# Transformer block with windowed attention, gated scan, MLP and routed experts

A Trainium2 kernel in raw Bass, and a series of changes to it. Each change is traced through the code, then its result is given.

The kernel walks four sequences of 512 tokens through windowed attention, a gated scan and a dense MLP, while 39 expert tiles of 128 routed rows are worked on in steps placed between the parts of each sequence. PE fills PSUM banks such as `GA`, `GB`, `GC` and the two `S` banks, Scalar and Vector empty them into SBUF, Pool prepares weights and moves rows by indirect DMA, and the sync queue loads and stores. The helper `sequences` gives the engines that call it the same order: `lead` for the first sequence, twelve steps in each middle one, and the remaining tiles in the last. No engine is ordered against another except by counted semaphores, some of them raised in advance with `sem_inc` so that the first use of a buffer does not block.

## The inputs

The reference program's inputs, by name, type and shape:

~~~text
L0_attn_x: float32 [4, 512, 128]
L0_attn_ln1_g: float32 [128]
L0_attn_ln1_b: float32 [128]
L0_attn_ln2_g: float32 [128]
L0_attn_ln2_b: float32 [128]
L0_attn_W_qkv: float32 [128, 384]
L0_attn_W_O: float32 [128, 128]
L0_attn_b_O: float32 [128]
L0_attn_W_ug: float32 [128, 256]
L0_attn_b_ug: float32 [256]
L0_attn_B_w: float32 [128, 128]
L0_attn_A: float32 [128]
L0_attn_C_w: float32 [128, 128]
L0_attn_mlp_W1: float32 [128, 512]
L0_attn_mlp_b1: float32 [512]
L0_attn_mlp_W2: float32 [512, 128]
L0_attn_mlp_b2: float32 [128]
L0_ffn_router_ln_w: float32 [128]
L0_ffn_router_ln_b: float32 [128]
L0_ffn_router_w: float32 [128, 8]
L0_ffn_router_b: float32 [8]
L0_ffn_exp_ln_w: float32 [8, 128]
L0_ffn_exp_ln_b: float32 [8, 128]
L0_ffn_w1: float32 [8, 128, 512]
L0_ffn_b1: float32 [8, 512]
L0_ffn_w2: float32 [8, 512, 128]
L0_ffn_b2: float32 [8, 128]
L0_ffn_out_ln_w: float32 [128]
L0_ffn_out_ln_b: float32 [128]
~~~

## The kernel

This version passes the check below. Parts that the changes do not touch are left out, as marked.

~~~python
from contextlib import ExitStack
import numpy as np
import concourse.bass as bass
from concourse import mybir
ALU = mybir.AluOpType
ACT = mybir.ActivationFunctionType
F32 = mybir.dt.float32
BF16 = mybir.dt.bfloat16
I32 = mybir.dt.int32
U32 = mybir.dt.uint32
AX_X = mybir.AxisListType.X
P = 128
D = 128
NB, SEQ = 4, 512
T = NB * SEQ // P
TB = SEQ // P
H, DH = 16, 8
HG = 4
W = 32
NBLK = SEQ // W
NCH = NBLK // 2
E, FF, K = 8, 512, 2
FC = FF // P
NT = (NB * SEQ * K) // P + E - 1
MB = NB * SEQ // P
EPS = 1e-5
NEG = -1e30
C_ID = 0
C_TRI = C_ID + P
C_HEAD = C_TRI + P
C_BLK = C_HEAD + H
C_MASK = C_BLK + W
C_RESET = C_MASK + 4 * W
C_IE = C_RESET + E * T
C_J = C_IE + E
C_TI = C_J + MB
C_SEL = C_TI + NT
C_ONE = C_SEL + 1
C_ID0 = C_ONE + E
C_PAD = C_ID0 + K * T
C_N = C_PAD + NT
V_G1, V_B1, V_G2, V_B2, V_BU, V_A, V_RW, V_RB = range(8)
V_M1 = 8
V_N = V_M1 + FC
K_W1 = 0
K_W2 = K_W1 + FF
K_EW = K_W2 + FC * D
K_EB = K_EW + 1
K_B1 = K_EB + 1
K_B2 = K_B1 + FC
K_N = K_B2 + D
R_G, R_O, R_M2, R_OB = 0, D, 2 * D, 3 * D
R_N = 4 * D
QR = 32
RP = 3 * QR
RING = 6
STEPS = 12
LEAD = 9
DR = D + 1
MAGIC = 0x5F3759DF
def constants():
    c = np.zeros((P, C_N), np.float32)
    p = np.arange(P)
    c[:, C_ID:C_ID + P] = np.eye(P)
    c[:, C_TRI:C_TRI + P] = p[:, None] < p[None, :]
    c[:, C_HEAD:C_HEAD + H] = p[:, None] // DH == np.arange(H)[None, :]
    c[:, C_BLK:C_BLK + W] = p[:, None] // W == np.arange(W)[None, :] // DH
    q, k = p[:, None] % W, np.arange(2 * W)[None, :]
    band = (k > q) & (k <= q + W)
    c[:, C_MASK:C_MASK + 2 * W] = np.where(band & (k >= W), 0.0, NEG)
    c[:, C_MASK + 2 * W:C_MASK + 4 * W] = np.where(band, 0.0, NEG)
    c[:, C_RESET:C_RESET + E * T] = np.arange(E * T)[None, :] % T != 0
    c[:, C_IE:C_IE + E] = np.arange(E)
    c[:, C_J:C_J + MB] = np.arange(MB) * P
    c[:, C_TI:C_TI + NT] = np.arange(NT)
    c[:, C_ONE:C_ONE + E] = 1.0
    c[:, C_SEL] = p % QR == 0
    for n in range(K * T):
        c[:, C_ID0 + n] = n * P + p
    for n in range(NT):
        c[:, C_PAD + n] = (K * T + n) * P + p
    return c
def program(nc, x_d, const_d, vec_d, row_d, wqkv_d, wo_d, wug_d, bw_d, cw_d, m1_d, m2_d,
            rw_d, rb_d, pk_d, ow_d, out_d):
    xs_d = nc.dram_tensor("sorted_rows", (NT * P, DR), F32).ap()
    es_d = nc.dram_tensor("expert_rows", ((K * T + NT) * P, D), F32).ap()
    mm = nc.tensor.matmul
    ctx = ExitStack()
    with ctx:
        def sb(name, shape, dt=F32):
            return ctx.enter_context(nc.sbuf_tensor(name, shape, dt))
        def bank(name):
            return ctx.enter_context(nc.psum_tensor(name, [P, 512], F32))
        def sem(name):
            return ctx.enter_context(nc.semaphore(name))
# ... lines 96 to 113 left out
        ones = sb("ones", [P, P])
        half = sb("half", [P, T // 2])
        ident = const[:, C_ID:C_ID + P]
        x = sb("x", [P, T, D])
        xn = sb("xn", [P, T, D])
        xrow = sb("xrow", [P, T, DR])
        xhat = xrow[:, :, 0:D]
# ... lines 121 to 131 left out
        texp = sb("texp", [1, NT], I32)
        xa = sb("xa", [P, SEQ])
        qT = sb("qT", [P, SEQ])
        kT = sb("kT", [P, SEQ])
        kx = sb("kx", [P, 4, HG, W + SEQ])
        vx = sb("vx", [P, NBLK, D])
        vT = sb("vT", [P, SEQ])
        drive = sb("drive", [P, SEQ])
        states = sb("states", [P, SEQ])
        gate = sb("gate", [P, SEQ])
        smax = sb("smax", [P, 2, 8])
        sc = sb("sc", [P, 2, 512])
        pr = sb("pr", [P, 2, 512])
        xrT = pr
        pT = sb("pT", [P, NBLK, HG, 2, W])
        rden = sb("rden", [P, SEQ])
        oT = sb("oT", [P, SEQ])
        yS = sb("yS", [P, SEQ])
        mix = sb("mix", [P, 3, SEQ])
        x2 = sb("x2", [P, SEQ])
        spare = sb("spare", [P, 1])
        st2 = sb("st2", [P, TB, 6])
        ln2 = sb("ln2", [P, 8, TB])
        hh = sb("hh", [P, SEQ])
        hT = sb("hT", [P, SEQ])
        gT = sb("gT", [P, FC, SEQ])
        rowf = sc[0:RP, 0, 0:R_N]
        ET = E * T
        early = gT[:, :, :].rearrange("p c n -> p (c n)")
        logit = early[:, 0:ET].rearrange("p (t e) -> p t e", e=E)
        top = early[:, ET:2 * ET].rearrange("p (t e) -> p t e", e=8)
# ... lines 163 to 181 left out
        GA, GB, GC = bank("GA"), bank("GB"), bank("GC")
        S = [bank("S0"), bank("S1")]
        OV, XT, EO = bank("OV"), bank("XT"), bank("EO")
        XT4 = [GA, GB, S[0], S[1]]
        x_in = [sem(f"x_in{b}") for b in range(NB)]
        w_in = sem("w_in")
        wm_in = sem("wm_in")
        wo_in = sem("wo_in")
        xs_zero = sem("xs_zero")
        zero_set = sem("zero_set")
        rw_set = sem("rw_set")
        pool_ids = sem("pool_ids")
        row_ids = sem("row_ids")
        scattered = [sem("scattered0"), sem("scattered1")]
        row_in = [sem(f"row_in{n}") for n in range(RING)]
        pk_in = [sem(f"pk_in{n}") for n in range(RING)]
        row_out = [sem(f"row_out{n}") for n in range(RING)]
        gathered = [sem(f"gathered{b}") for b in range(NB)]
        texp_ready = sem("texp_ready")
        stored = sem("stored")
        pool_const = sem("pool_const")
        xa_ready = sem("xa_ready")
        dve = sem("dve_chain")
        comb_chain = sem("comb_chain")
        pool_setup = sem("pool_setup")
        xh_ready = sem("xh_ready")
        pe_xT = sem("pe_xT")
        act_xT = sem("act_xT")
        act_xn = sem("act_xn")
        nmr_ready = sem("nmr_ready")
        norm1 = sem("norm1")
        act_weigh = sem("act_weigh")
        act_warm = sem("act_warm")
# ... lines 215 to 228 left out
        act_q, act_k, act_kx, act_drive, act_gate = sem("act_q"), sem("act_k"), sem("act_kx"), sem("act_drive"), sem("act_gate")
        act_exp, act_y, act_hT, act_gelu = sem("act_exp"), sem("act_y"), sem("act_hT"), sem("act_gelu")
        dve_kx, dve_vx, dve_scan, dve_max = sem("dve_kx"), sem("dve_vx"), sem("dve_scan"), sem("dve_max")
        dve_sub, dve_pT, dve_rden, dve_oT = sem("dve_sub"), sem("dve_pT"), sem("dve_rden"), sem("dve_oT")
        dve_attn, dve_h, dve_acc = sem("dve_attn"), sem("dve_h"), sem("dve_acc")
        var_ready, rstd_ready = sem("var_ready"), sem("rstd_ready")
        pe_xeT, act_xeT, pe_he, act_he, pe_eo, dve_eo = (
            sem("pe_xeT"), sem("act_xeT"), sem("pe_he"), sem("act_he"), sem("pe_eo"), sem("dve_eo"))
# ... lines 237 to 239 left out
        def tok3(ap):
            return ap.rearrange("p (t d) -> p t d", d=D)
        def chain(eng, count):
            def link(ins):
                count[0] += 1
                ins.then_inc(dve, 1)
                eng.wait_ge(dve, count[0])
            return link
        def after(t, k):
            return t[0], t[1] + k
        def tile(t):
            return t[0] * RING + t[1]
        def turn_of(t):
            return t[0] + t[1] // RING
        def exists(t):
            return not isinstance(t[0], int) or 0 <= tile(t) < NT
        def need(eng, semaphore, value):
            if not isinstance(value, int) or value > 0:
                eng.wait_ge(semaphore, value)
        def spread(b):
            heads = [(m, g) for m in range(4) for g in range(HG)]
            n = 6 if isinstance(b, int) and b == 0 else 10
            return heads[:n], heads[n:]
        def sequences(eng, attend, step, start=lambda n: None, end=lambda n: None, unroll=False):
            first = LEAD - 2
            drain = NT - first - (NB - 2) * STEPS
            def lead(n):
                start(n)
                late = n - (STEPS - 2)
                if late >= 0:
                    for s in range(late, late + 1 if n < STEPS - 1 else LEAD):
                        step((0, s - 2))
            attend(0, lead)
            if unroll:
                for b in range(1, NB - 1):
                    attend(b, lambda n: step((0, (b - 1) * STEPS + first + n)))
            else:
                with eng.Fori(1, NB - 1) as b:
                    attend(b, lambda n: step(((b - 1) * (STEPS // RING), first + n)))
            def last(n):
                if n < drain:
                    step((0, NT - drain + n))
                end(n)
            attend(NB - 1, last)
        @block.sync
        def _(sp):
            for b in range(NB):
                sp.dma_start(x[:, b * TB:(b + 1) * TB, :], x_d[b].rearrange("(t p) d -> p t d", p=P)
                             ).then_inc(x_in[b], 16)
            for dst, src in ((const[:, :], const_d), (vec[:, :], vec_d), (rw[:, 0:E], rw_d),
# ... lines 290 to 299 left out
            def load_packet(t):
                u = t[1] % RING
                need(sp, dve_eo, tile(t) - RING + 1)
                e = sp.value_load(texp[0:1, bass.ds(tile(t), 1)], min_val=0, max_val=E - 1)
                sp.dma_start(pk[:, u * K_N:(u + 1) * K_N], pk_d[bass.ds(e, 1)].rearrange("a p n -> p (a n)")
                             ).then_inc(pk_in[u], 16)
            def load_rows(t):
                u = t[1] % RING
                need(sp, pe_xeT, tile(t) - RING + 1)
                need(sp, pool_ids, tile(t) - RING + 1)
                sp.dma_start(xg[:, u, :], xs_d[bass.ds(tile(t) * P, P), :]).then_inc(row_in[u], 16)
            sp.wait_ge(xs_zero, 16)
            sp.wait_ge(texp_ready, 1)
# ... lines 313 to 328 left out
            for b in range(NB):
                for k in range(K):
                    sp.dma_start(rowsk[:, k, b * TB:(b + 1) * TB, :],
                                 es_d[bass.ds((k * T + b * TB) * P, TB * P), :].rearrange(
                                     "(t p) d -> p t d", p=P)).then_inc(gathered[b], 16)
            def put(tiles):
                sp.dma_start(out_d.rearrange("b (t p) d -> p (b t) d", p=P)[:, tiles, :], comb[:, tiles, :]
                             ).then_inc(stored, 16)
            for b in range(2, NB):
                sp.wait_ge(out_ready, b - 1)
                put(slice(b * TB, b * TB + TB))
            sp.wait_ge(out0_ready, 1)
            put(slice(0, T // 2))
            sp.wait_ge(stored, 16 * (NB - 1))
        @block.gpsimd
        def _(pool):
            pool.memset(rw[:, E:W], 0.0).then_inc(rw_set, 1)
            pool.memset(half[:, :], -0.5).then_inc(pool_const, 1)
            pool.memset(ones[:, :], 1.0).then_inc(pool_const, 1)
            pool.memset(kx[:, :, :, 0:W], 0.0).then_inc(pool_const, 1)
# ... lines 349 to 353 left out
            pool.wait_ge(wm_in, 64)
            pool.tensor_tensor(wdrive[:, :], bw[:, :], wug[:, 0:D], ALU.add).then_inc(pool_setup, 1)
            pool.tensor_copy(wv[:, :].rearrange("p (m g d) -> p m g d", m=4, g=HG),
                             wqkv[:, 2 * D:3 * D].rearrange("p (g m d) -> p m g d", g=HG, m=4)
                             ).then_inc(pool_setup, 1)
            pool.tensor_copy(identb[:, :], ident).then_inc(pool_setup, 1)
            pool.tensor_copy(maskb[:, :], const[:, C_MASK:C_MASK + 4 * W]).then_inc(pool_setup, 1)
            pool.tensor_tensor(sel0[:, :], ones[0:RP, :], const[0:RP, C_SEL:C_SEL + 1].to_broadcast([RP, P]),
                               ALU.mult).then_inc(pool_setup, 1)
            pool.tensor_tensor(rowf[:, R_M2:R_M2 + D], rowf[:, R_M2:R_M2 + D], rowf[:, R_OB:R_OB + D], ALU.add
                               ).then_inc(pool_setup, 1)
            pool.wait_ge(pool_setup, 6)
            pool.tensor_copy(rowp[:, :], rowf).then_inc(pool_setup, 1)
            pool.wait_ge(pool_setup, 7)
            pool.tensor_tensor(rowf, rowf, rowp[:, :], ALU.subtract).then_inc(pool_setup, 1)
            pool.wait_ge(pool_setup, 8)
            pool.tensor_copy(rowp[QR:2 * QR, :], rowf[QR:2 * QR]).then_inc(pool_setup, 1)
            pool.wait_ge(pool_setup, 9)
            pool.tensor_copy(rowp[2 * QR:RP, :], rowf[2 * QR:RP]).then_inc(pool_setup, 1)
            pool.wait_ge(pool_setup, 10)
            pool.tensor_tensor(rowf[2 * QR:RP], rowf[2 * QR:RP], rowp[2 * QR:RP, :], ALU.subtract
                               ).then_inc(pool_setup, 1)
            pool.wait_ge(pool_setup, 11)
            pool.tensor_copy(rowp[2 * QR:RP, :], rowf[2 * QR:RP]).then_inc(pool_setup, 1)
            pool.wait_ge(pool_setup, 12)
            for k in range(K):
                for h in range(2):
                    first = h * T // 2
                    if k:
                        pool.wait_ge(scattered[h], 16 * T // 2)
                    pool.tensor_copy(xrow[:, first:first + T // 2, D:DR].rearrange("p t d -> p (t d)").bitcast(I32),
                                     const[:, C_ID0 + k * T + first:C_ID0 + k * T + first + T // 2]
                                     ).then_inc(row_ids, 1)
                    pool.wait_ge(row_ids, 2 * k + h + 1)
                    if k == 0 and h == 0:
                        pool.wait_ge(slots_ready, 1)
                        pool.wait_ge(xs_zero, 16)
                        pool.wait_ge(xh_ready, NB)
                    for t in range(first, first + T // 2):
                        pool.indirect_dma_start(xs_d, bass.IndirectOffsetOnAxis(ap=sloti[:, k, t:t + 1], axis=0),
                                                xrow[:, t, :], None).then_inc(scattered[h], 16)
            def attend(b, beside):
                for n in range(6):
                    beside(n)
                pool.wait_ge(var_ready, b + 1)
                pool.tensor_tensor(ln2[:, 4, :], ln2[:, 3, :], half[:, 0:TB], ALU.pow).then_inc(rstd_ready, 1)
                for n in range(6, STEPS):
                    beside(n)
            def take_ids(t):
                u = t[1] % RING
                pool.wait_ge(row_in[u], 16 * turn_of(t) + 16)
                need(pool, row_out[u], 16 * turn_of(t))
                pool.tensor_copy(ids[:, u:u + 1], xg[:, u, D:DR].bitcast(I32)).then_inc(pool_ids, 1)
            def scatter(t):
                u = t[1] % RING
                pool.wait_ge(dve_eo, tile(t) + 1)
                pool.wait_ge(pool_ids, tile(t) + 1)
                pool.indirect_dma_start(es_d, bass.IndirectOffsetOnAxis(ap=ids[:, u:u + 1], axis=0),
                                        eo[:, u, :], None).then_inc(row_out[u], 16)
            def step(t):
                for part, k in ((take_ids, 2), (scatter, 0)):
                    if exists(after(t, k)):
                        part(after(t, k))
            sequences(pool, attend, step, unroll=True)
            def norm3(h):
                pool.wait_ge(var3_ready, h + 1)
                pool.tensor_tensor(rstd3[:, h * T // 2:(h + 1) * T // 2], ln3[:, 3, :], half[:, :], ALU.pow
                                   ).then_inc(rstd3_ready, 1)
            norm3(0)
# ... lines 423 to 429 left out
        def _(act):
            def norm(tiles):
                for t in tiles:
                    ins = act.activation(xn[:, t, :], x[:, t, :], ACT.Identity, scale=lnt[:, 5, t:t + 1],
                                         bias=lnt[:, 10, t:t + 1])
                ins.then_inc(norm1, 1)
            act.wait_ge(nmr_ready, 1)
            norm(range(T // 4))
            act.wait_ge(w_in, 64)
            def first_norm(b):
                act.activation(xa[:, :] if b == 0 else xn1T[:, b * SEQ:(b + 1) * SEQ], XT4[b][:, :], ACT.Identity,
                               scale=vec[:, V_G1:V_G1 + 1], bias=vec[:, V_B1:V_B1 + 1]
                               ).then_inc(xa_ready if b == 0 else act_xn, 1)
            for b in range(NB):
                act.wait_ge(pe_xT, b + 1)
                if b >= 2:
                    act.wait_ge(pe_logit, b - 1)
                act.activation(xrT[:, b % 2, :], XT4[b][:, :], ACT.Identity,
                               scale=vec[:, V_RW:V_RW + 1], bias=vec[:, V_RB:V_RB + 1]).then_inc(act_xT, 1)
                if b == 0:
                    first_norm(0)
            for b in range(1, NB):
                first_norm(b)
            norm(range(T // 4, T // 2))
            def start(n):
                if n == 4:
                    norm(range(T // 2, T))
                if n == 1:
                    act.wait_ge(diff_ready, 1)
                    act.activation(gw[:, 2, :], gw[:, 3, :], ACT.Exp).then_inc(diff_exp, 1)
            def warm(function, n):
                need(act, act_warm, n)
                act.activation(spare[:, :], const[:, C_ONE:C_ONE + 1], function).then_inc(act_warm, 1)
            act.sem_inc(act_gelu, FC)
            act.sem_inc(act_y, 1)
            act.wait_ge(pool_const, 3)
            def attend(b, beside):
                act.wait_ge(pe_q, b + 1)
                act.activation(qT[:, :], GA[:, :], ACT.Identity, scale=float(DH) ** -0.5).then_inc(act_q, 1)
                act.wait_ge(pe_k, b + 1)
                act.wait_ge(dve_kx, b + 1)
                need(act, act_kx, b)
                act.activation(kT[:, :], GB[:, :], ACT.Identity).then_inc(act_k, 1)
                beside(0)
                act.wait_ge(pe_drive, b + 1)
                act.wait_ge(dve_scan, b + 1)
                act.activation(drive[:, :], GC[:, :], ACT.Identity, bias=vec[:, V_BU:V_BU + 1]).then_inc(act_drive, 1)
                act.wait_ge(act_k, b + 1)
                act.wait_ge(pe_scores, NCH * b + NCH)
                mine = spread(b)[1]
                for i, (m, g) in enumerate(mine):
                    ins = act.activation(kx[:, m, g, W:], kT[:, :], ACT.Identity,
                                         scale=const[:, C_HEAD + 4 * g + m:C_HEAD + 4 * g + m + 1])
                    if i == len(mine) - 3:
                        beside(1)
                ins.then_inc(act_kx, 1)
                act.wait_ge(pe_gate, b + 2)
                act.activation(gate[:, :], GB[:, :], ACT.Tanh, scale=0.5).then_inc(act_gate, 1)
                beside(2)
                beside(3)
                warm(ACT.Exp, 2 * b)
                for c in range(NCH):
                    act.wait_ge(dve_sub, NCH * b + c + 3)
                    act.wait_ge(dve_pT, NCH * b + c + 1)
                    act.activation(pr[:, c % 2, :], sc[:, c % 2, :], ACT.Exp).then_inc(act_exp, 1)
                act.wait_ge(pe_y, b + 1)
                act.activation(yS[:, :], GA[:, :], ACT.Identity).then_inc(act_y, 1)
                warm(ACT.Gelu, 2 * b + 1)
                for n in range(4, 9):
                    beside(n)
                act.wait_ge(pe_hT, b + 1)
                act.activation(hT[:, :], GB[:, :], ACT.Identity, scale=vec[:, V_G2:V_G2 + 1],
                               bias=vec[:, V_B2:V_B2 + 1]).then_inc(act_hT, 1)
                beside(9)
                act.wait_ge(pe_mlp2, b + 1)
                for c in range(FC):
                    act.wait_ge(pe_mlp1, FC * b + c + 1)
                    act.activation(gT[:, c, :], [GA, GB, GC, GA][c][:, :], ACT.Gelu,
                                   bias=vec[:, V_M1 + c:V_M1 + c + 1]).then_inc(act_gelu, 1)
                for n in range(10, STEPS):
                    beside(n)
            def gelu(t):
                u, i = t[1] % 2, tile(t)
                act.wait_ge(pe_he, i + 1)
                need(act, pe_eo, i - 1)
                b1 = (t[1] % RING) * K_N + K_B1
                for c in range(FC):
                    ins = act.activation(heT[:, u, c * P:(c + 1) * P], S[u][:, c * P:(c + 1) * P], ACT.Gelu,
                                         bias=pk[:, b1 + c:b1 + c + 1])
                ins.then_inc(act_he, 1)
            def rows_T(t):
                i, u, w = tile(t), t[1] % 2, (t[1] % RING) * K_N
                act.wait_ge(pe_xeT, i + 1)
                act.wait_ge(pk_in[t[1] % RING], 16 * turn_of(t) + 16)
                need(act, pe_he, i - 1)
                act.activation(xeT[:, u, :], XT[:, 0:P], ACT.Identity, scale=pk[:, w + K_EW:w + K_EW + 1],
                               bias=pk[:, w + K_EB:w + K_EB + 1]).then_inc(act_xeT, 1)
            def step(t):
                for part, k in ((rows_T, 2), (gelu, 1)):
                    if exists(after(t, k)):
                        part(after(t, k))
# ... lines 531 to 544 left out
        def _(pe):
            pe.wait_ge(w_in, 64)
            pe.wait_ge(rw_set, 1)
            def turn(b):
                pe.wait_ge(xh_ready, b + 1)
                for t in range(TB):
                    last = nc.tensor.transpose(XT4[b][:, t * P:(t + 1) * P],
                                               xhat[:, b * TB + t, :], ident)
                last.then_inc(pe_xT, 1)
            def route(b):
                pe.wait_ge(act_xT, b + 1)
                for q in range(4):
                    last = mm(GC[q * W:(q + 1) * W, b * P:(b + 1) * P], rw[:, :],
                              xrT[:, b % 2, :].rearrange("p (t q j) -> p t q j", q=4, j=W)[:, :, q, :],
                              start=True, stop=True)
                last.then_inc(pe_logit, 1)
# ... lines 561 to 563 left out
                    turn(b + 1)
                route(b)
            def start(n):
                if n == 0:
                    pe.wait_ge(picks_ready, 1)
                    pe.wait_ge(pool_const, 3)
                    mm(XT[:, 0:ET], const[:, C_TRI:C_TRI + P], picks, start=True, stop=True)
                    mm(EO[:, 0:ET], ones[:, :], picks, start=True, stop=True).then_inc(pe_rank, 1)
            pe.sem_inc(pe_scores, NCH)
            pe.sem_inc(pe_gate, 1)
            pe.sem_inc(pe_pv, 1)
            pe.sem_inc(pe_mlp2, 1)
            pe.wait_ge(pool_setup, 5)
            pe.wait_ge(act_xn, 1)
            pe.wait_ge(logit_read, 1)
            def bias_row(out, at):
                mm(out, sel0[:, :], rowp[:, at:at + D].unsqueeze(1).to_broadcast([RP, TB, D]),
                   start=True, stop=False, skip_group_check=True)
            def sums(out, h):
                q, k = slice(h * SEQ // 2, (h + 1) * SEQ // 2), slice(h * NBLK // 2, (h + 1) * NBLK // 2)
                for s in range(2):
                    for g in range(HG):
                        last = mm(out[g * W:(g + 1) * W, q], const[:, C_BLK:C_BLK + W], pT[:, k, g, s, :],
                                  start=(s == 0), stop=(s == 1), skip_group_check=True)
                last.then_inc(pe_den, 1)
            def per_tile(out, lhs, rhs, h=None):
                for t in range(TB) if h is None else range(h * TB // 2, (h + 1) * TB // 2):
                    last = mm(out[:, t * P:(t + 1) * P], lhs[:, t * P:(t + 1) * P], rhs, start=False,
                              stop=(t == TB - 1), skip_group_check=True)
                return last
            def pv(kb, first):
                n = 2 if kb + 1 < NBLK else 1
                lo = pT[:, kb, 0, 1, :]
                for g in range(HG):
                    rhs = bass.AP(lo.tensor, lo.offset + g * 2 * W, [list(lo.ap[0]), [HG * 2 * W - W, n], [1, W]])
                    last = mm(OV[g * W:(g + 1) * W, kb * W:(kb + n) * W], vx[:, kb, g * W:(g + 1) * W], rhs,
                              start=first, stop=(kb == NBLK - 1), skip_group_check=True)
                return last
            def attend(b, beside):
                pe.wait_ge(xa_ready, b + 1)
                pe.wait_ge(act_gelu, FC * b + 4)
                mm(GA[:, :], wqkv[:, 0:D], xa[:, :], start=True, stop=True).then_inc(pe_q, 1)
                mm(GB[:, :], wqkv[:, D:2 * D], xa[:, :], start=True, stop=True).then_inc(pe_k, 1)
                beside(0)
                mm(GC[:, :], wdrive[:, :], xa[:, :], start=True, stop=True).then_inc(pe_drive, 1)
                pe.wait_ge(act_q, b + 1)
                mm(GA[:, :], wv[:, :], xa[:, :], start=True, stop=True).then_inc(pe_v, 1)
                pe.wait_ge(act_k, b + 1)
                pe.wait_ge(pool_setup, 12)
                bias_row(GB[:, :], R_G)
                per_tile(GB, xa, wug[:, D:2 * D]).then_inc(pe_gate, 1)
                for n in range(1, 4):
                    beside(n)
                pe.wait_ge(dve_kx, b + 2)
                pe.wait_ge(act_kx, b + 1)
                if isinstance(b, int) and b == 0:
                    pe.wait_ge(act_xn, NB - 1)
                    pe.wait_ge(wo_in, 16 * 5)
                else:
                    pe.wait_ge(act_he, min(NT, (b - 1) * STEPS + LEAD - 2 + 5) if isinstance(b, int) else
                               (b - 1) * STEPS + LEAD - 2 + 5)
                for c in range(NCH + 3):
                    if c < NCH:
                        pe.wait_ge(dve_sub, NCH * b + c + 1)
                        m0 = maskb[:, 0:4 * W].rearrange("p (a k) -> p a k", a=2).unsqueeze(2).to_broadcast([P, 2, HG, 2 * W]) \
                            if c == 0 else maskb[:, 2 * W:4 * W].unsqueeze(1).to_broadcast([P, 2 * HG, 2 * W])
                        mm(S[c % 2][:, :], identb[:, :], m0, start=True, stop=False, skip_group_check=True)
                        for k in range(2):
# ... lines 632 to 637 left out
                    if c == 3:
                        pe.wait_ge(dve_scan, b + 2)
                        pe.wait_ge(dve_vx, b + 1)
                        for t in range(TB):
                            last = mm(GA[:, t * P:(t + 1) * P], states[:, t * P:(t + 1) * P], cw[:, :],
                                      start=True, stop=True)
# ... lines 644 to 674 left out
                for c in range(FC):
                    if c == 0:
                        pe.wait_ge(act_y, b + 2)
                    if c == 2:
                        pe.wait_ge(dve_attn, b + 1)
# ... lines 680 to 693 left out
            def rows_T(t):
                i, u = tile(t), t[1] % RING
                pe.wait_ge(row_in[u], 16 * turn_of(t) + 16)
                need(pe, act_xeT, i)
                nc.tensor.transpose(XT[:, 0:P], xg[:, u, 0:D], ident).then_inc(pe_xeT, 1)
            def layer1(t):
                i, u, w = tile(t), t[1] % 2, (t[1] % RING) * K_N + K_W1
                pe.wait_ge(act_xeT, i + 1)
                pe.wait_ge(pk_in[t[1] % RING], 16 * turn_of(t) + 16)
                need(pe, act_he, i - 1)
                for c in range(FC):
                    last = mm(S[u][:, c * P:(c + 1) * P], pk[:, w + c * P:w + (c + 1) * P], xeT[:, u, :],
                              start=True, stop=True)
                last.then_inc(pe_he, 1)
            def layer2(t):
                i, u, w = tile(t), t[1] % 2, (t[1] % RING) * K_N + K_W2
                pe.wait_ge(act_he, i + 1)
                need(pe, dve_eo, i)
                for c in range(FC):
                    last = mm(EO[:, 0:P], heT[:, u, c * P:(c + 1) * P], pk[:, w + c * P:w + (c + 1) * P],
                              start=(c == 0), stop=(c == FC - 1))
                last.then_inc(pe_eo, 1)
            def step(t):
                for part, k in ((rows_T, 2), (layer1, 1), (layer2, 0)):
                    if exists(after(t, k)):
                        part(after(t, k))
            sequences(pe, attend, step, start=start)
        @block.vector
        def _(v):
# ... lines 723 to 725 left out
            def moments(stats, out, done=dve):
                me, ve, mo, vo = (stats[:, :, n] for n in (1, 2, 4, 5))
                tt(out[:, 0, :], me, mo, ALU.add).then_inc(done, 1)
                tt(out[:, 1, :], me, mo, ALU.subtract).then_inc(done, 1)
                tt(out[:, 2, :], ve, vo, ALU.add).then_inc(done, 1)
                return 3
# ... lines 732 to 759 left out
            count[0] += 1
            stt(lnt[:, 10, :], lnt[:, 0, :], -1.0, lnt[:, 5, :], ALU.mult, ALU.mult).then_inc(nmr_ready, 1)
            v.wait_ge(dve, count[0])
            for b in range(NB):
# ... lines 764 to 801 left out
                ins = tt(slotf[:, k, :, :], pick[:, k, :, :], base[:, :].rearrange("p (e t) -> p e t", e=E), ALU.mult)
            link(ins)
            for k in range(K):
                ins = v.tensor_reduce(slots[:, k, :], slotf[:, k, :, :].rearrange("p e t -> p t e"), AX_X, ALU.add)
            link(ins)
            v.tensor_copy(sloti[:, :, :], slots[:, :, :]).then_inc(slots_ready, 1)
            link(tt(tcmp[:, :, :], const[0:1, C_TI:C_TI + NT].unsqueeze(2).to_broadcast([1, NT, E]),
                    blocks[0:1, 1, :].unsqueeze(1).to_broadcast([1, NT, E]), ALU.is_ge))
            link(v.tensor_reduce(texpf[:, 0, :], tcmp[:, :, :], AX_X, ALU.add))
            link(ts(texpf[:, 1, :], texpf[:, 0, :], float(E - 1), None, ALU.min))
            v.tensor_copy(texp[:, :], texpf[:, 1, :]).then_inc(texp_ready, 1)
            def start(n):
                if n == 4:
                    v.wait_ge(diff_exp, 1)
                    ts(gw[:, 3, :], gw[:, 2, :], 1.0, None, ALU.add).then_inc(gates, 1)
                    v.wait_ge(gates, 1)
                    v.reciprocal(gw[:, 0, :], gw[:, 3, :]).then_inc(gates, 1)
                    v.wait_ge(gates, 2)
                    tt(gw[:, 1, :], gw[:, 2, :], gw[:, 0, :], ALU.mult).then_inc(gates, 1)
            CH = 12
            k0 = count[0]
            def attend(b, beside):
                n = [0]
                def link1(ins):
                    n[0] += 1
                    ins.then_inc(dve, 1)
                    v.wait_ge(dve, b * CH + k0 + n[0])
                v.wait_ge(act_k, b + 1)
                v.wait_ge(pe_scores, NCH * b + NCH)
                beside(0)
                for i, (m, g) in enumerate(spread(b)[0]):
                    if i == 8:
                        beside(1)
                    ins = ts(kx[:, m, g, W:], kT[:, :], const[:, C_HEAD + 4 * g + m:C_HEAD + 4 * g + m + 1],
                             None, ALU.mult)
                ins.then_inc(dve_kx, 1)
                beside(2)
                v.wait_ge(pe_pv, b + 1)
                v.wait_ge(pe_v, b + 1)
                link1(v.transpose(vT[:, :], GA[:, :]))
                tt(vx[:, :, :].rearrange("p k (g m d) -> p (k g) m d", g=HG, m=4),
                   vT[:, :].rearrange("p (n d) -> p n d", d=DH).unsqueeze(2).to_broadcast([P, NBLK * HG, 4, DH]),
                   const[:, C_BLK:C_BLK + W].rearrange("p (m d) -> p m d", m=4).unsqueeze(1).to_broadcast(
                       [P, NBLK * HG, 4, DH]), ALU.mult).then_inc(dve_vx, 1)
                beside(3)
                v.wait_ge(act_drive, b + 1)
                v.tensor_tensor_scan(states[:, :], vec[:, V_A:V_A + 1].to_broadcast([P, SEQ]), drive[:, :], 0.0,
                                     ALU.mult, ALU.add).then_inc(dve_scan, 1)
                for c in range(NCH + 1):
# ... lines 851 to 862 left out
                        v.wait_ge(act_exp, NCH * b + i + 1)
                        v.transpose(pT[:, 2 * i:2 * i + 2, :, :, :].rearrange("p a g s q -> p (a g s q)"),
                                    pr[:, i % 2, :]).then_inc(dve_pT, 1)
                for h in range(2):
                    q = slice(h * SEQ // 2, (h + 1) * SEQ // 2)
                    v.wait_ge(pe_den, 2 * b + h + 1)
                    v.reciprocal(rden[:, q], [GC, GB][h][:, q]).then_inc(dve_rden, 1)
                    v.wait_ge(dve_rden, 2 * b + h + 1)
                    v.wait_ge(pe_pv, b + 2)
                    tt(oT[:, q], OV[:, q], rden[:, q], ALU.mult).then_inc(dve_oT, 1)
                beside(4)
                v.wait_ge(act_y, b + 2)
                v.wait_ge(norm1, 3)
                link1(tt(mix[:, 0, :], yS[:, :], xn[:, bass.ds(b * TB, TB), :].rearrange("p t d -> p (t d)"), ALU.add))
                v.wait_ge(pe_attn, b + 1)
                tt(mix[:, 1, :], GC[:, :], yS[:, :], ALU.subtract).then_inc(dve_attn, 1)
                v.wait_ge(dve_attn, b + 1)
                v.wait_ge(act_gate, b + 1)
                link1(stt(mix[:, 2, :], gate[:, :], 1.0, mix[:, 1, :], ALU.add, ALU.mult))
                link1(stt(x2[:, :], mix[:, 2, :], 0.5, mix[:, 0, :], ALU.mult, ALU.add))
                beside(5)
                for t in range(TB):
                    ins = v.bn_stats(st2[:, t, :], x2[:, t * D:(t + 1) * D])
                link1(ins)
                n[0] += moments(st2, ln2)
                v.wait_ge(dve, b * CH + k0 + n[0])
                link1(ts(ln2[:, 0, :], ln2[:, 0, :], 0.5, None, ALU.mult))
                link1(tt(ln2[:, 1, :], ln2[:, 1, :], ln2[:, 1, :], ALU.mult))
                link1(stt(ln2[:, 2, :], ln2[:, 1, :], D / 4, ln2[:, 2, :], ALU.mult, ALU.add))
                ts(ln2[:, 3, :], ln2[:, 2, :], 1.0 / D, EPS, ALU.mult, ALU.add).then_inc(var_ready, 1)
                if not (isinstance(b, int) and b == NB - 1):
                    v.wait_ge(pe_gate, b + 2)
                    v.tensor_copy(xa[:, :], xn1T[:, bass.ds((b + 1) * SEQ, SEQ)]).then_inc(xa_ready, 1)
                beside(6)
                v.wait_ge(rstd_ready, b + 1)
                for t in range(TB):
                    ins = ts(hh[:, t * D:(t + 1) * D], x2[:, t * D:(t + 1) * D], ln2[:, 0, t:t + 1],
                             ln2[:, 4, t:t + 1], ALU.subtract, ALU.mult)
                ins.then_inc(dve_h, 1)
                beside(7)
                link1(tt(mix[:, 0, :], x2[:, :], x[:, bass.ds(b * TB, TB), :].rearrange("p t d -> p (t d)"), ALU.add))
                for k in range(8, 11):
                    beside(k)
                v.wait_ge(pe_mlp2, b + 2)
                for h in range(2):
                    v.wait_ge(scattered[h], 16 * K * T // 2)
                tt(acc[:, bass.ds(b * TB, TB), :], tok3(OV[:, :]), tok3(mix[:, 0, :]), ALU.add
                   ).then_inc(dve_acc, 1)
                for k in range(11, STEPS):
                    beside(k)
                assert n[0] == CH, n[0]
            def finish(t):
                i, u, w = tile(t), t[1] % RING, (t[1] % RING) * K_N + K_B2
                v.wait_ge(pe_eo, i + 1)
                need(v, row_out[u], 16 * turn_of(t))
                tt(eo[:, u, :], EO[:, 0:P], pk[:, w:w + D], ALU.add).then_inc(dve_eo, 1)
            def step(t):
                if exists(t):
                    finish(t)
            HT2 = T // 2
            def combine(h):
                n = [h * 9]
                tiles = range(h * HT2, (h + 1) * HT2)
                def link3(ins):
                    n[0] += 1
                    ins.then_inc(comb_chain, 1)
                    v.wait_ge(comb_chain, n[0])
                if h == 0:
                    for t in tiles:
                        v.wait_ge(gathered[t // TB], 16 * K)
                        ins = ts(comb[:, t, :], rowsk[:, 0, t, :], gw[:, 0, t:t + 1], None, ALU.mult)
                    link3(ins)
# ... lines 935 to 967 left out
def kernel(**inputs):
# ... lines 969 to 971 left out
    def at(n):
        return a["L0_attn_" + n]
    def ft(n):
        return a["L0_ffn_" + n]
# ... lines 976 to 993 left out
    args = [nc.dram_tensor(f"in_{n}", v.shape, mybir.dt.from_np(v.dtype), kind="ExternalInput").ap()
            for n, v in arrays.items()]
    out = nc.dram_tensor("out_0", (NB, SEQ, D), F32, kind="ExternalOutput").ap()
# ... lines 997 to 1000 left out
~~~

## The check

Each version is built for the chip and then run in the instruction-level simulator with its race detector on. The run must end, and the outputs must be finite and agree with the reference within bounds. A version can fail by a data race (a PSUM bank conflict among them), a semaphore race, a deadlock, NaN or inf, wrong values, a read of memory that it has not written, or a refusal by the build. The simulator fills memory that was never written with NaN and refuses most reads of bytes that still belong to an earlier tile.

## Change 1, to the kernel above

~~~diff
--- before.py
+++ after.py
@@ -368,7 +368,6 @@
             pool.tensor_tensor(rowf, rowf, rowp[:, :], ALU.subtract).then_inc(pool_setup, 1)
             pool.wait_ge(pool_setup, 8)
             pool.tensor_copy(rowp[QR:2 * QR, :], rowf[QR:2 * QR]).then_inc(pool_setup, 1)
-            pool.wait_ge(pool_setup, 9)
             pool.tensor_copy(rowp[2 * QR:RP, :], rowf[2 * QR:RP]).then_inc(pool_setup, 1)
             pool.wait_ge(pool_setup, 10)
             pool.tensor_tensor(rowf[2 * QR:RP], rowf[2 * QR:RP], rowp[2 * QR:RP, :], ALU.subtract
~~~

The change removes Pool's wait for `pool_setup` at 9, which stood between the two copies of residuals from `rowf` into `rowp`. Two things are to be checked: whether the copies on partitions `QR:2 * QR` and `2 * QR:RP` share no bytes read or written, and whether `pool_setup` at 10 still means that both copies have finished before the next subtraction.

The first copy reads `rowf[QR:2 * QR]` and writes `rowp[QR:2 * QR, :]`; with `QR = 32` both are partitions 32 to 63. The second copy has `2 * QR:RP`, partitions 64 to 95, on both sides. What they read was written by the subtraction with the eighth `pool_setup` increment, and `pool.wait_ge(pool_setup, 8)` still stands ahead of both. The Trainium skill's page "GPSIMD Engine Reference" states that consecutive Pool instructions are no barrier between the Q7 cores, so the copies may overlap. They have no partition in common, so no core meets another on the same bytes.

Each setup instruction raises `pool_setup` by 1 on completion. Eight are done when the first copy issues. The copies are the ninth and tenth, and the eleventh stands behind `pool.wait_ge(pool_setup, 10)`. A count of 10 therefore needs both copies, whichever ends first. The next subtraction rewrites partitions 64 to 95 of `rowf` only after the second copy has read them.

Verdict: it passes the check.

Result: the version passed the check.

## Change 2, to the kernel above

~~~diff
--- before.py
+++ after.py
@@ -55,7 +55,7 @@
 RP = 3 * QR
 RING = 6
 STEPS = 12
-LEAD = 9
+LEAD = 10
 DR = D + 1
 MAGIC = 0x5F3759DF
 def constants():
@@ -147,6 +147,7 @@
         rden = sb("rden", [P, SEQ])
         oT = sb("oT", [P, SEQ])
         yS = sb("yS", [P, SEQ])
+        xy = sb("xy", [P, SEQ])
         mix = sb("mix", [P, 3, SEQ])
         x2 = sb("x2", [P, SEQ])
         spare = sb("spare", [P, 1])
@@ -191,6 +192,7 @@
         zero_set = sem("zero_set")
         rw_set = sem("rw_set")
         pool_ids = sem("pool_ids")
+        pool_mix = sem("pool_mix")
         row_ids = sem("row_ids")
         scattered = [sem("scattered0"), sem("scattered1")]
         row_in = [sem(f"row_in{n}") for n in range(RING)]
@@ -376,6 +378,12 @@
             pool.wait_ge(pool_setup, 11)
             pool.tensor_copy(rowp[2 * QR:RP, :], rowf[2 * QR:RP]).then_inc(pool_setup, 1)
             pool.wait_ge(pool_setup, 12)
+            def add_y(b):
+                pool.wait_ge(act_y, b + 2)
+                pool.wait_ge(norm1, 3)
+                need(pool, rstd_ready, b)
+                pool.tensor_tensor(xy[:, :], yS[:, :], xn[:, b * TB:(b + 1) * TB, :].rearrange("p t d -> p (t d)"),
+                                   ALU.add).then_inc(pool_mix, 1)
             for k in range(K):
                 for h in range(2):
                     first = h * T // 2
@@ -390,10 +398,16 @@
                         pool.wait_ge(xs_zero, 16)
                         pool.wait_ge(xh_ready, NB)
                     for t in range(first, first + T // 2):
+                        if k == 1 and t == T - 4:
+                            add_y(0)
                         pool.indirect_dma_start(xs_d, bass.IndirectOffsetOnAxis(ap=sloti[:, k, t:t + 1], axis=0),
                                                 xrow[:, t, :], None).then_inc(scattered[h], 16)
             def attend(b, beside):
-                for n in range(6):
+                for n in range(4):
+                    beside(n)
+                if b:
+                    add_y(b)
+                for n in range(4, 6):
                     beside(n)
                 pool.wait_ge(var_ready, b + 1)
                 pool.tensor_tensor(ln2[:, 4, :], ln2[:, 3, :], half[:, 0:TB], ALU.pow).then_inc(rstd_ready, 1)
@@ -818,7 +832,7 @@
                     v.reciprocal(gw[:, 0, :], gw[:, 3, :]).then_inc(gates, 1)
                     v.wait_ge(gates, 2)
                     tt(gw[:, 1, :], gw[:, 2, :], gw[:, 0, :], ALU.mult).then_inc(gates, 1)
-            CH = 12
+            CH = 11
             k0 = count[0]
             def attend(b, beside):
                 n = [0]
@@ -872,14 +886,13 @@
                     tt(oT[:, q], OV[:, q], rden[:, q], ALU.mult).then_inc(dve_oT, 1)
                 beside(4)
                 v.wait_ge(act_y, b + 2)
-                v.wait_ge(norm1, 3)
-                link1(tt(mix[:, 0, :], yS[:, :], xn[:, bass.ds(b * TB, TB), :].rearrange("p t d -> p (t d)"), ALU.add))
                 v.wait_ge(pe_attn, b + 1)
                 tt(mix[:, 1, :], GC[:, :], yS[:, :], ALU.subtract).then_inc(dve_attn, 1)
                 v.wait_ge(dve_attn, b + 1)
                 v.wait_ge(act_gate, b + 1)
                 link1(stt(mix[:, 2, :], gate[:, :], 1.0, mix[:, 1, :], ALU.add, ALU.mult))
-                link1(stt(x2[:, :], mix[:, 2, :], 0.5, mix[:, 0, :], ALU.mult, ALU.add))
+                v.wait_ge(pool_mix, b + 1)
+                link1(stt(x2[:, :], mix[:, 2, :], 0.5, xy[:, :], ALU.mult, ALU.add))
                 beside(5)
                 for t in range(TB):
                     ins = v.bn_stats(st2[:, t, :], x2[:, t * D:(t + 1) * D])
~~~

The change moves the sum of `yS` and `xn` from Vector to Pool, into a new buffer `xy` signalled by `pool_mix`, and raises `LEAD` to 10. Two things are to be checked: whether `add_y(0)`, queued ahead of the last four scatters, waits on nothing that needs those scatters, and whether each `add_y(b)` overwrites `xy` only after Vector has read the previous sum.

`add_y(0)` stands in Pool's queue at `k == 1`, `t == 12`, before scatters 12 to 15. It waits for `act_y` at 2 and `norm1` at 3; `need(pool, rstd_ready, b)` issues nothing for 0. Scalar raises `act_y` by `act.sem_inc(act_y, 1)` and again with `yS` of sequence 0, and its third `norm` follows at `n == 4`, ahead of its wait for `pe_hT`. In sequence 0 `lead` issues steps only from `n == 10`, and Vector's wait on `scattered[h]` stands after `beside(10)`. Both counts are reached without the four scatters.

For later sequences `add_y(b)` waits for `rstd_ready` at `b`. Pool raises that count behind `var_ready` at `b`, which Vector raises after the linked write of `x2` that reads `xy`. Each overwrite follows the read, and `v.wait_ge(pool_mix, b + 1)` orders the next read behind the new sum.

One link left `attend`, and `CH` went from 12 to 11. With `LEAD = 10` the sequences finish 8, 12, 12 and 7 tiles, which is `NT = 39`.

Verdict: it passes the check.

Result: the version passed the check.

## Change 3, on top of change 1

~~~diff
--- before.py
+++ after.py
@@ -449,10 +449,8 @@
                     first_norm(0)
             for b in range(1, NB):
                 first_norm(b)
-            norm(range(T // 4, T // 2))
+            norm(range(T // 4, T))
             def start(n):
-                if n == 4:
-                    norm(range(T // 2, T))
                 if n == 1:
                     act.wait_ge(diff_ready, 1)
                     act.activation(gw[:, 2, :], gw[:, 3, :], ACT.Exp).then_inc(diff_exp, 1)
@@ -572,7 +570,7 @@
             pe.sem_inc(pe_gate, 1)
             pe.sem_inc(pe_pv, 1)
             pe.sem_inc(pe_mlp2, 1)
-            pe.wait_ge(pool_setup, 5)
+            pe.wait_ge(pool_setup, 12)
             pe.wait_ge(act_xn, 1)
             pe.wait_ge(logit_read, 1)
             def bias_row(out, at):
@@ -608,7 +606,6 @@
                 pe.wait_ge(act_q, b + 1)
                 mm(GA[:, :], wv[:, :], xa[:, :], start=True, stop=True).then_inc(pe_v, 1)
                 pe.wait_ge(act_k, b + 1)
-                pe.wait_ge(pool_setup, 12)
                 bias_row(GB[:, :], R_G)
                 per_tile(GB, xa, wug[:, D:2 * D]).then_inc(pe_gate, 1)
                 for n in range(1, 4):
@@ -871,7 +868,7 @@
                     tt(oT[:, q], OV[:, q], rden[:, q], ALU.mult).then_inc(dve_oT, 1)
                 beside(4)
                 v.wait_ge(act_y, b + 2)
-                v.wait_ge(norm1, 3)
+                v.wait_ge(norm1, 2)
                 link1(tt(mix[:, 0, :], yS[:, :], xn[:, bass.ds(b * TB, TB), :].rearrange("p t d -> p (t d)"), ALU.add))
                 v.wait_ge(pe_attn, b + 1)
                 tt(mix[:, 1, :], GC[:, :], yS[:, :], ALU.subtract).then_inc(dve_attn, 1)
~~~

The change merges the last two `norm` calls into one before `attend`, lowers Vector's `norm1` wait to 2, and moves PE's wait for `pool_setup` at 12 ahead of the sequences. Two things are to be checked: whether `norm1` at 2 means every tile of `xn` is written, and whether Pool can bring `pool_setup` to 12 without work that PE issues after its wait.

`norm` puts its increment on the last activation of each call. The first call writes tiles 0 to 3 of `xn`; `norm(range(T // 4, T))` writes tiles 4 to 15, so the second increment rides on tile 15. The Trainium skill's page "TensorE: Matmul & The Clock Gate" states that Scalar's queue is strict FIFO, which puts that activation behind the other fifteen. Both calls stand before `attend`, behind `act.wait_ge(nmr_ready, 1)`, and `v.wait_ge(norm1, 2)` asks for exactly the two increments.

Pool's twelve `pool_setup` increments come in a straight line. Its printed waits on the way are `wm_in` at 64, which counts loads, and its own counts 6, 7, 8, 10 and 11. Its wait for `slots_ready` stands behind 12. PE, stopped ahead of its sequences, holds back none of this. Once the count is 12, `wdrive`, `wv`, `identb`, `maskb`, `sel0` and `rowp` are complete before the first `mm` of `attend`, and `bias_row` is covered by the same wait.

Verdict: it passes the check.

Result: the version passed the check.

## Change 4, on top of change 2

~~~diff
--- before.py
+++ after.py
@@ -192,7 +192,7 @@
         zero_set = sem("zero_set")
         rw_set = sem("rw_set")
         pool_ids = sem("pool_ids")
-        pool_mix = sem("pool_mix")
+        xy_ready = sem("xy_ready")
         row_ids = sem("row_ids")
         scattered = [sem("scattered0"), sem("scattered1")]
         row_in = [sem(f"row_in{n}") for n in range(RING)]
@@ -378,12 +378,15 @@
             pool.wait_ge(pool_setup, 11)
             pool.tensor_copy(rowp[2 * QR:RP, :], rowf[2 * QR:RP]).then_inc(pool_setup, 1)
             pool.wait_ge(pool_setup, 12)
+            def norm2(b):
+                pool.wait_ge(var_ready, b + 1)
+                pool.tensor_tensor(ln2[:, 4, :], ln2[:, 3, :], half[:, 0:TB], ALU.pow).then_inc(rstd_ready, 1)
             def add_y(b):
                 pool.wait_ge(act_y, b + 2)
                 pool.wait_ge(norm1, 3)
                 need(pool, rstd_ready, b)
                 pool.tensor_tensor(xy[:, :], yS[:, :], xn[:, b * TB:(b + 1) * TB, :].rearrange("p t d -> p (t d)"),
-                                   ALU.add).then_inc(pool_mix, 1)
+                                   ALU.add).then_inc(xy_ready, 1)
             for k in range(K):
                 for h in range(2):
                     first = h * T // 2
@@ -398,8 +401,8 @@
                         pool.wait_ge(xs_zero, 16)
                         pool.wait_ge(xh_ready, NB)
                     for t in range(first, first + T // 2):
-                        if k == 1 and t == T - 4:
-                            add_y(0)
+                        if k == 1 and t == T - 2:
+                            norm2(0)
                         pool.indirect_dma_start(xs_d, bass.IndirectOffsetOnAxis(ap=sloti[:, k, t:t + 1], axis=0),
                                                 xrow[:, t, :], None).then_inc(scattered[h], 16)
             def attend(b, beside):
@@ -409,8 +412,8 @@
                     add_y(b)
                 for n in range(4, 6):
                     beside(n)
-                pool.wait_ge(var_ready, b + 1)
-                pool.tensor_tensor(ln2[:, 4, :], ln2[:, 3, :], half[:, 0:TB], ALU.pow).then_inc(rstd_ready, 1)
+                if b:
+                    norm2(b)
                 for n in range(6, STEPS):
                     beside(n)
             def take_ids(t):
@@ -825,7 +828,7 @@
             link(ts(texpf[:, 1, :], texpf[:, 0, :], float(E - 1), None, ALU.min))
             v.tensor_copy(texp[:, :], texpf[:, 1, :]).then_inc(texp_ready, 1)
             def start(n):
-                if n == 4:
+                if n == 8:
                     v.wait_ge(diff_exp, 1)
                     ts(gw[:, 3, :], gw[:, 2, :], 1.0, None, ALU.add).then_inc(gates, 1)
                     v.wait_ge(gates, 1)
@@ -886,12 +889,16 @@
                     tt(oT[:, q], OV[:, q], rden[:, q], ALU.mult).then_inc(dve_oT, 1)
                 beside(4)
                 v.wait_ge(act_y, b + 2)
+                if isinstance(b, int) and b == 0:
+                    v.wait_ge(norm1, 3)
+                    tt(xy[:, :], yS[:, :], xn[:, 0:TB, :].rearrange("p t d -> p (t d)"), ALU.add
+                       ).then_inc(xy_ready, 1)
                 v.wait_ge(pe_attn, b + 1)
                 tt(mix[:, 1, :], GC[:, :], yS[:, :], ALU.subtract).then_inc(dve_attn, 1)
                 v.wait_ge(dve_attn, b + 1)
                 v.wait_ge(act_gate, b + 1)
                 link1(stt(mix[:, 2, :], gate[:, :], 1.0, mix[:, 1, :], ALU.add, ALU.mult))
-                v.wait_ge(pool_mix, b + 1)
+                v.wait_ge(xy_ready, b + 1)
                 link1(stt(x2[:, :], mix[:, 2, :], 0.5, xy[:, :], ALU.mult, ALU.add))
                 beside(5)
                 for t in range(TB):
~~~

The change returns the first sum into `xy` to Vector, renames the semaphore `xy_ready`, queues `norm2(0)` before the last two scatters, and moves the gate arithmetic to `n == 8`. Two things are to be checked: whether `var_ready` reaches 1 without those two scatters, and whether the increments of `xy_ready` by Vector and Pool stay ordered so that each count names one sequence's sum.

`norm2(0)` stands before scatters 14 and 15 and waits for `var_ready` at 1. Vector raises that in sequence 0 after the moments of `x2`. Its printed waits up to there are on results of PE and Scalar, such as `pe_den`, `act_y`, `norm1`, `pe_attn` and `act_gate`, and on its own counts, `xy_ready` at 1 now among them. The wait on `scattered[h]` comes after `beside(10)`, and `lead` issues no expert step before `n == 10`. The gate arithmetic at `n == 8` also lies behind `var_ready`. So Pool passes `norm2(0)`, issues the two scatters, and Vector finds `rstd_ready` at 1.

The first increment of `xy_ready` rides on Vector's sum for sequence 0; Pool adds three, from `add_y(1)` to `add_y(3)`. `add_y(b)` waits for `rstd_ready` at `b`, which follows `var_ready` at `b`, which follows the `x2` that waited for `xy_ready` at `b` and read `xy`. The increments cannot change places, and count `b + 1` names the sum of sequence `b`.

Verdict: it passes the check.

Result: the version passed the check.

## Change 5, on top of change 4

~~~diff
--- before.py
+++ after.py
@@ -828,7 +828,7 @@
             link(ts(texpf[:, 1, :], texpf[:, 0, :], float(E - 1), None, ALU.min))
             v.tensor_copy(texp[:, :], texpf[:, 1, :]).then_inc(texp_ready, 1)
             def start(n):
-                if n == 8:
+                if n == 4:
                     v.wait_ge(diff_exp, 1)
                     ts(gw[:, 3, :], gw[:, 2, :], 1.0, None, ALU.add).then_inc(gates, 1)
                     v.wait_ge(gates, 1)
~~~

The change moves Vector's gate arithmetic in `start` from `n == 8` back to `n == 4`, ahead of the first sequence's residual sum. Two things are to be checked: whether Scalar can raise `diff_exp` without anything Vector issues after `beside(4)`, and whether `gw` is free to be written there, with `gates` still ordering its three steps.

Before `beside(4)` in sequence 0 Vector has transposed `pr`, each time behind `v.wait_ge(act_exp, NCH * b + i + 1)`. Scalar issues those `Exp` chunks after its `beside(1)`, where `start` waits for `diff_ready` and issues the activation that raises `diff_exp`. The Trainium skill's page "PSUM — Partial Sum Buffer" states that Scalar's queue is strict FIFO, so this activation lies ahead of chunks that Vector has already consumed. `v.wait_ge(diff_exp, 1)` at `n == 4` asks for nothing that Vector has yet to issue. Nor does it hang on the two scatters that Pool keeps behind `norm2(0)`, since those chunks were made without them.

`gw[:, 3, :]` is Scalar's input there and `gw[:, 2, :]` its output. `diff_exp` at 1 means that the one is read and the other written, so Vector may overwrite `gw[:, 3, :]`. `v.wait_ge(gates, 1)` puts that write before the reciprocal into `gw[:, 0, :]`, and `v.wait_ge(gates, 2)` puts the reciprocal before the product into `gw[:, 1, :]`.

Verdict: it passes the check.

Result: the version passed the check.

## Change 6, on top of change 3

~~~diff
--- before.py
+++ after.py
@@ -258,7 +258,7 @@
                 eng.wait_ge(semaphore, value)
         def spread(b):
             heads = [(m, g) for m in range(4) for g in range(HG)]
-            n = 6 if isinstance(b, int) and b == 0 else 10
+            n = 4 if isinstance(b, int) and b == 0 else 10
             return heads[:n], heads[n:]
         def sequences(eng, attend, step, start=lambda n: None, end=lambda n: None, unroll=False):
             first = LEAD - 2
@@ -368,6 +368,7 @@
             pool.tensor_tensor(rowf, rowf, rowp[:, :], ALU.subtract).then_inc(pool_setup, 1)
             pool.wait_ge(pool_setup, 8)
             pool.tensor_copy(rowp[QR:2 * QR, :], rowf[QR:2 * QR]).then_inc(pool_setup, 1)
+            pool.wait_ge(pool_setup, 9)
             pool.tensor_copy(rowp[2 * QR:RP, :], rowf[2 * QR:RP]).then_inc(pool_setup, 1)
             pool.wait_ge(pool_setup, 10)
             pool.tensor_tensor(rowf[2 * QR:RP], rowf[2 * QR:RP], rowp[2 * QR:RP, :], ALU.subtract
@@ -449,8 +450,9 @@
                     first_norm(0)
             for b in range(1, NB):
                 first_norm(b)
-            norm(range(T // 4, T))
             def start(n):
+                if n == 2:
+                    norm(range(T // 4, T))
                 if n == 1:
                     act.wait_ge(diff_ready, 1)
                     act.activation(gw[:, 2, :], gw[:, 3, :], ACT.Exp).then_inc(diff_exp, 1)
@@ -570,7 +572,7 @@
             pe.sem_inc(pe_gate, 1)
             pe.sem_inc(pe_pv, 1)
             pe.sem_inc(pe_mlp2, 1)
-            pe.wait_ge(pool_setup, 12)
+            pe.wait_ge(pool_setup, 5)
             pe.wait_ge(act_xn, 1)
             pe.wait_ge(logit_read, 1)
             def bias_row(out, at):
@@ -606,6 +608,7 @@
                 pe.wait_ge(act_q, b + 1)
                 mm(GA[:, :], wv[:, :], xa[:, :], start=True, stop=True).then_inc(pe_v, 1)
                 pe.wait_ge(act_k, b + 1)
+                pe.wait_ge(pool_setup, 12)
                 bias_row(GB[:, :], R_G)
                 per_tile(GB, xa, wug[:, D:2 * D]).then_inc(pe_gate, 1)
                 for n in range(1, 4):
~~~

The change gives Vector four heads of `kx` in sequence 0, moves the merged `norm` to `n == 2`, and restores the `pool_setup` waits at 9, 5 and 12. Two things are to be checked: whether Scalar reaches that `norm` without needing anything Vector does after its `norm1` wait, and whether the two parts of `spread(0)` cover every head of `kx` once.

Scalar meets `beside(2)` of sequence 0 after writing `gate` and before the `Exp` chunks and `yS`. The `norm` placed there adds no wait and carries the second `norm1` increment on tile 15. Vector's line ahead of `v.wait_ge(norm1, 2)` is `v.wait_ge(act_y, b + 2)`, which needs `yS` of sequence 0. Scalar issues `yS` behind the `norm`, so it has passed the `norm` before Vector comes to that wait.

`heads` has 16 pairs. For sequence 0 Vector takes `heads[:4]` and Scalar `heads[4:]`, 4 and 12 with none shared. Scalar's `len(mine) - 3` is 9, so its `beside(1)` still runs once. Vector does not reach `i == 8`, but its `beside(1)` would issue nothing in sequence 0. Heads 4 to 9 pass to Vector in sequence 1 behind `pe_scores` at 16: 8 raised in advance and the eight chunks that PE issued after `act_kx` at 1.

PE reads `wdrive` and `wv` behind `pool_setup` at 5, and `bias_row` reads `rowp` behind 12.

Verdict: it passes the check.

Result: the version passed the check.

## Change 7, on top of change 2

~~~diff
--- before.py
+++ after.py
@@ -55,7 +55,7 @@
 RP = 3 * QR
 RING = 6
 STEPS = 12
-LEAD = 10
+LEAD = 9
 DR = D + 1
 MAGIC = 0x5F3759DF
 def constants():
~~~

The change sets `LEAD` back to 9 and keeps `add_y` on Pool with `xy` and `pool_mix`. Two things are to be checked: whether the steps from `sequences` still run every tile once, with PE's `act_he` count matching the steps issued before it reuses `S`, and whether Pool reaches each `add_y(b)` without waiting for tiles that Vector finishes after its `pool_mix` wait.

With `LEAD = 9`, `first` is 7 and `drain` is 39 - 7 - 24 = 8. `lead` issues steps -2 to 6, the middle sequences 7 to 18 and 19 to 30, and `last` 31 to 38. `exists` drops the negative tiles, so each of 39 tiles is finished once. Before the scores of sequence `b`, PE has run `beside(0)` to `beside(3)`, the last with step 12(b - 1) + 10. `layer1` works one tile ahead, so 12(b - 1) + 12 tiles have used `S`. The wait on `act_he` comes to 12, 24 and 36, the same counts.

`add_y(0)` stands among the scatters and needs `act_y` at 2 and `norm1` at 3, which Scalar raises before sequence 0 has any step. In later sequences Pool first runs `beside(0)` to `beside(3)`. The last `scatter` there needs the tile that Vector finishes in its own `beside(3)`, ahead of `v.wait_ge(pool_mix, b + 1)`. `take_ids` runs two tiles ahead in a ring of 6, so its slot was freed by the scatter four tiles behind that step.

Verdict: it passes the check.

Result: the version passed the check.

## Change 8, on top of change 2

~~~diff
--- before.py
+++ after.py
@@ -398,8 +398,6 @@
                         pool.wait_ge(xs_zero, 16)
                         pool.wait_ge(xh_ready, NB)
                     for t in range(first, first + T // 2):
-                        if k == 1 and t == T - 4:
-                            add_y(0)
                         pool.indirect_dma_start(xs_d, bass.IndirectOffsetOnAxis(ap=sloti[:, k, t:t + 1], axis=0),
                                                 xrow[:, t, :], None).then_inc(scattered[h], 16)
             def attend(b, beside):
~~~

The change removes the call `add_y(0)` from Pool's scatter loop, leaving the calls that `attend` makes under `if b:`. Two things are to be checked: whether `scattered[1]` still reaches the count that Vector awaits before writing `acc`, and whether `xy` is written and `pool_mix` reaches 1 for sequence 0 before Vector's wait ahead of `x2`.

`scattered[1]` is raised by 16 for each of tiles 8 to 15, once for each of two values of `k`: 16 scatters, 256 in all. Vector's wait is `16 * K * T // 2`, also 256. The removed call issued no scatter, so this count still fits.

`pool_mix` is raised only inside `add_y`. The remaining call stands in Pool's `attend` under `if b:`, so it runs for sequences 1, 2 and 3. In sequence 0 Vector comes to `v.wait_ge(pool_mix, b + 1)` with the value 1, and no increment has been made. Pool, in its `attend(0)`, skips the call and stops at `pool.wait_ge(var_ready, b + 1)`, also 1. Vector raises `var_ready` only after `x2`, behind its own wait. The first increment of `pool_mix` would come from `add_y(1)`, which Pool reaches only after `attend(0)`.

Each waits for the other at count 0. `xy` is also unwritten for sequence 0, but the wait stands before the read. `dve_h` stays at 0, so PE cannot raise `pe_hT` in sequence 0 and Scalar stops as well.

Verdict: it deadlocks.

Result: the version deadlocked.

~~~text
DeadlockException: Deadlock detected!
simulate(): machine quiescent with 30 timeline(s) still parked — deadlock:
  core 0 I-1003: parked on SemWait { wait: SyncWait { sync_type: semaphore, id: 173, ant_name: Some("pe_hT"), wait_mode: sem_ge_imm, wait_value: Some(1), wait_reg: None }, receive_overhead_ns: 8 }
  core 0 I-1005: parked on DeviceAcquire { device: Engine { engine: Activation, component: WAIT_STAGE }, role: OTHER, parts: DeviceParts { mask: 65535, mode: 0 } }
  core 0 I-175: parked on SemWait { wait: SyncWait { sync_type: semaphore, id: 198, ant_name: Some("pe_xeT"), wait_mode: sem_ge_reg, wait_value: None, wait_reg: Some("SP_tmp_172") }, receive_overhead_ns: 0 }
  core 0 I-1788: parked on DeviceAcquire { device: Engine { engine: PE, component: WAIT_STAGE }, role: OTHER, parts: DeviceParts { mask: 65535, mode: 0 } }
[cut]
~~~
